# A change to a kernel

A Trainium2 kernel in raw Bass. Each change is traced through the code before it is run; then its result is given, and at the end why.

## The inputs

From the reference program:

~~~python
kernel_name = 'mk_adaln_ffn_d2_seqx_r8_a4c9dd'
~~~

The reference program's inputs, by name, type and shape:

~~~text
x: float32 [128, 32, 512]
itok_B_78_3631: int32 [128]
itok_B_3_7: int32 [128]
L0_cond_log_dt: float32 [32]
L0_cond_C: float32 [32, 64, 2]
L0_cond_log_A_real: float32 [32, 64]
L0_cond_A_imag: float32 [32, 64]
L0_cond_D: float32 [32]
L0_ffn_base_w: float32 [512, 512]
L0_ffn_base_b: float32 [512]
L0_ffn_A: float32 [64, 512]
L0_ffn_B: float32 [16, 512, 64]
L0_ffn_router_w: float32 [16, 512]
L1_cond_weight: float32 [8, 512, 512]
L1_ffn_weight: float32 [512, 512]
L1_ffn_bias: float32 [512]
L1_ffn_centroids: float32 [64, 512]
L1_ffn_assignments: int32 [512]
~~~

## The kernel

This version passes the check below. Parts that the changes do not touch are left out, as marked.

~~~python
import math
from contextlib import ExitStack
import concourse.bass as bass
from concourse import mybir
P = 128
B, H, L = 128, 32, 512
LB = L // P
NM = 64
E, R = 16, 64
AR = R + E
IDS = 8
C = 64
GH = 4
NG = H // GH
XB = 3
TB = 4
NT = B // TB + IDS - 1
TD = 6
TK = 3
NTD = 40
NS = -(-NT // TD)
PAIRS = NT // 3
XR = 6
DR = 4
RB = 6
FA, FB = 16, 32
KPITCH = L + P
SCALING = 0.5
MAGIC = 1.5 * 2.0 ** 23
TURN = 6.283185
DOTS = 6
NWT = LB + 1
PREP = [("expert", e) for e in range(E)] + [("ffn", k) for k in range(LB)] + [("centroids", 0)]
HW = L // 2 + AR // 2
REC = R + 1
PLACES = B * H + P
NQ = 2
LISTS = E
SB = 4
SLOTS = 80
NBATCH = SLOTS // SB
DL = 8
# ... lines 43 to 49 stand in the diff
RAW_AFTER = {1: 5, 3: 6, 5: 7}
KEPT = 12
# ... lines 52 to 58 stand in the diff
IDLE = 8
UNUSED = (96, 2000)
UNITS = [(GH * g, GH) for g in range(NG - 1)] + [(H - 4, 2), (H - 2, 2)]
NU = len(UNITS)
Y_LAST = H - 3
FILLS = [(1, 0), (8, 1), (8, 9)]
FILL = 17
SPARES = FILL * P
D_ROWS = NQ * B * H + SPARES + IDLE * P
REC_ROWS = LISTS * PLACES + IDLE * P
F32 = mybir.dt.float32
F32R = mybir.dt.float32r
I32 = mybir.dt.int32
BF16 = mybir.dt.bfloat16
U32 = mybir.dt.uint32
ALU = mybir.AluOpType
ACT = mybir.ActivationFunctionType
AX = mybir.AxisListType.X
def build(nc, x, lengths, adapter_ids, log_dt, ssm_c, log_a_real, a_imag, ssm_d, base_w, base_b,
          lora_a, lora_b, router_w, cond_w, ffn_w, ffn_bias, centroids, assignments, out):
    ctx = ExitStack()
    def sem(name):
        return ctx.enter_context(nc.semaphore(name))
    def alloc(stack, name, shape, dt=F32):
        return stack.enter_context(nc.sbuf_tensor(name, shape, dt))
    k_dram = nc.dram_tensor("k_rev", (2, H, KPITCH), F32, kind="Internal").ap()
    x1_dram = nc.dram_tensor("x1_base_sorted", (B * H, L), F32, kind="Internal").ap()
    d_dram = nc.dram_tensor("expert_deltas_sorted", (D_ROWS, L), F32, kind="Internal").ap()
    x1_tile = nc.dram_tensor("x1_by_tile", (NT, P, L), F32, kind="Internal").ap()
    rec_dram = nc.dram_tensor("gated_by_expert", (REC_ROWS, REC), F32, kind="Internal").ap()
    with ctx:
        ident = alloc(ctx, "ident", [P, P])
        ones_r = alloc(ctx, "ones_r", [P, P], F32R)
        tile_id = alloc(ctx, "tile_adapter", [1, NTD], I32)
        tile_src = alloc(ctx, "tile_of_part", [1, NTD], I32)
        sort_row = alloc(ctx, "sorted_row", [P, NG], U32)
        slot_off = alloc(ctx, "slot_threshold_added", [P, NTD])
        slot_row = alloc(ctx, "slot_out_row", [P, NTD], U32)
        after_blocks = ExitStack()
        bias_rows = alloc(after_blocks, "ffn_bias_hi_and_lo", [P, L], F32R)
        after_blocks.close()
        w_id = alloc(ctx, "cond_w", [P, LB, L])
        wide = alloc(ctx, "centroids_then_assignments", [P, L])
        l0 = ExitStack()
        scratch = ExitStack()
        flat = alloc(scratch, "setup", [P, 8 * 1024])
        scratch.close()
        bw = alloc(l0, "lora_b_hi_over_lo", [P, E, L], F32R)
        sk = [alloc(l0, f"hankel_{n}", [P, 2, L], F32R) for n in range(GH)]
        before_u = ExitStack()
        w_rev = alloc(before_u, "base_w_reversed", [P, LB, L])
        before_u.close()
        uT = [[alloc(l0, f"uT_{m}_{n}", [P, LB, B], F32R) for m in ("hi", "lo")] for n in range(2)]
        before_y = ExitStack()
        ctb = [alloc(before_y, f"merged_cT_{n}", [C, L])[:, :] for n in range(2)]
        before_y.close()
        yT = [[alloc(l0, f"yT_{m}_{n}", [P, LB, B], F32R) for m in ("hi", "lo")] for n in range(2)]
        b0_bc = alloc(l0, "base_b_bc", [P, L])
        xg = [alloc(l0, f"x_group_{n}", [P, GH, L]) for n in range(2)]
        iota_e = alloc(l0, "expert_marks", [P, E])
        rex = alloc(l0, "r_exp", [P, GH, E + 1])
        rsum = alloc(l0, "r_sum", [P, GH])
        rrest = alloc(l0, "r_rest", [P, GH, E])
        rtop = alloc(l0, "r_top", [P, NQ, GH])
        rmark = alloc(l0, "r_mark", [P, GH])
        rden = alloc(l0, "r_den", [P, GH])
        rw = alloc(l0, "r_weight", [P, GH, NQ])
        req = alloc(l0, "r_equal", [P, GH, E])
        roh = alloc(l0, "r_onehot", [P, GH, NQ, E], BF16)
        rcomb = alloc(l0, "r_either", [P, GH + 1, E], BF16)
        rsum2 = alloc(l0, "r_places_of_experts", [P, GH, E])
        rpos = alloc(l0, "r_place_terms", [P, GH, NQ, E])
        rplace = alloc(l0, "r_places", [P, GH * NQ])
        place_u = [alloc(l0, f"record_places_{n}", [P, GH * NQ], U32) for n in range(3)]
        level = alloc(l0, "places_taken", [P, E])
        level0 = alloc(l0, "places_first", [P, E])
        tri = alloc(l0, "tokens_ahead", [P, P], BF16)
        ones_b = alloc(l0, "ones_b", [P, P], BF16)
        row_id = alloc(l0, "delta_row_of_head", [P, H, NQ], I32)
        s_n = alloc(l0, "slot_counts", [P, E])
# ... lines 139 to 181 left out
        dl = [xg[n // GH][:, n % GH, :] for n in range(DL)]
# ... lines 183 to 298 left out
        last = ORDER[-1]
# ... lines 300 to 368 left out
        tb_ps = sem("slot_rows_in_psum")
        tb_rdy = sem("slot_rows_and_zero_rows_ready")
        s_pt = [sem(f"records_loaded_{n}") for n in range(PTS)]
        f_rdy = sem("fill_rows_ready")
        s_fill = sem("records_filled")
        tp_ps = sem("gatedT_in_psum")
        gh_rdy = sem("gatedT_hi")
        gl_rdy = sem("gatedT_lo")
        e_ps = sem("expert_in_psum")
        d_ev = sem("delta_ready")
        s_add = [sem(f"delta_added_{n}") for n in range(DL)]
        b_done = sem("base_added")
        x1_rdy = sem("x1_ready")
        x1_st = [sem(f"x1_stored_{n}") for n in range(XB)]
        s_fwl = sem("ffn_w_loaded")
        s_raw = [sem(f"cond_w_loaded_{n}") for n in range(4)]
        cw_hi = sem("cond_w_hi")
        cw_lo = sem("cond_w_lo")
        m_ps = sem("merged_in_psum")
        m_hi = sem("merged_hi")
        m_lo = sem("merged_lo")
        ct_mm = sem("merged_cT_in_psum")
        ct_ev = sem("merged_cT_evacuated")
        mc_ps = sem("merged_c_in_psum")
        mc_hi = sem("merged_c_hi")
        mc_ev = sem("merged_c_ready")
        s_l1c = sem("layer1_consts")
        s_xr = [sem(f"base_rows_loaded_{n}") for n in range(XR)]
        s_dr = [sem(f"deltas_loaded_{n}") for n in range(DR)]
        x1_sum = sem("x1_rows_ready")
        s_xst = [sem(f"x1_tile_stored_{n}") for n in range(XR)]
        xd_ps = sem("x1T_in_psum")
        xd_hi = sem("x1T_hi")
        xd_lo = sem("x1T_lo")
        dm_ps = sem("dots_in_psum")
        dt_half = sem("dots_halves_copied")
        dt_ev = sem("dots_evacuated")
        dt_sh = sem("dots_shifted_ready")
        dt_exp = sem("dots_exp_ready")
        cnt_ps = sem("hit_counts_in_psum")
        cs_rdy = sem("cluster_sel_ready")
        rs_ps = sem("row_sel_in_psum")
        s_rl = [sem(f"rows_loaded_{n}") for n in range(RB)]
        s_rk = [sem(f"rows_of_kept_loaded_{n}") for n in range(2)]
        ft_ps = sem("dense_in_psum")
        ft_ev = sem("dense_evacuated")
        br_rdy = sem("bias_rows_ready")
        ft_sel = sem("dense_selected")
        o_rdy = sem("out_tile_ready")
        k_rdy = sem("kept_out_tile_ready")
        s_kout = sem("kept_out_stored")
        s_out = [sem(f"out_stored_{n}") for n in range(RB)]
        block = ctx.enter_context(nc.Block())
        def weight_out(k, part):
            if k < LB:
                return wa[part][:, k, :, 0:L // 2]
            return wa[part][:, :, :, L // 2:HW]
        def weight_bank(k):
            return acc[k] if k < GH else wb[1]
        def weight_in_psum(k, cols):
            src = weight_bank(k)[:, 0:cols]
            if k < LB:
                return src.rearrange("p (h c) -> p h c", h=2)
            return src.rearrange("p (k h c) -> p k h c", k=LB, h=2)
        def prep_lows(t):
            return sum(kind != "centroids" for kind, n in PREP[:t])
        def x_buf(t):
            return t % XR if t < SHRINK else t % LB
        def d_buf(t):
            return t % DR if t < SHRINK else t % 2
        def turns(buf, t):
            return sum(buf(u) == buf(t) for u in range(t + 1))
        def next_user(buf, t):
            return [u for u in range(t + 1, NT) if buf(u) == buf(t)][0:1]
        def merged(m):
            return ORDER[m // LB], (m + 2 * (m >= NMERGE - LB)) % LB
        def merge_bank(m):
            return bb[m % 2][:, :] if m < NM2 else acc[m % LB]
        def centroid_bank(e):
            return wb[0][0:C, :] if e == 0 else acc[e - 1][0:C, :] if e < MC_FIRST else bb[0][0:C, :]
# ... lines 449 to 455 stand in the diff
            return MC_FIRST + sum(x < b for x in MC_BATCH)
        def merges_at(t):
            return [m for m in range(NM2, NMERGE) if MERGE_TURN[m] == t]
        class Chain:
            def __init__(self, eng, s, base=0):
                self.eng, self.s, self.base, self.n = eng, s, base, 0
                self.others = {}
            def after(self, ins, other=None):
                if other is not None:
                    self.others[other.name] = self.others.get(other.name, 0) + 1
                    ins.then_inc(other, 1)
                    self.eng.wait_ge(other, self.others[other.name])
                    return
                self.n += 1
                ins.then_inc(self.s, 1)
                self.eng.wait_ge(self.s, self.base + self.n)
        def load_x(sp, n, i, g):
            sp.dma_start(xg[n][:, i, :], x[:, bass.ds(GH * g + i, 1), :].rearrange("b h l -> b (h l)")
                         ).then_inc(s_x[n], 16)
        hankel = bass.AP(k_dram.tensor, 0, [[1, P], [H * KPITCH, 2], [KPITCH, H], [1, L]])
        def load_hankel(sp, g, i):
            src = hankel[:, :, bass.ds(GH * g + i, 1), :].rearrange("p s h l -> p s (h l)")
            sp.dma_start(sk[i][:, :, :].bitcast(F32), src).then_inc(s_sk[i], 16)
        def unit_buffer(u):
            return u % 2 if u < NU - 1 else 2
        def records_stored(n, u):
            return 16 * NQ * sum(UNITS[v][1] for v in range(n, u, 2))
        def records_ready(eng):
            eng.wait_ge(s_fill, 16 + 16 * len(FILLS))
            for n in range(2):
                eng.wait_ge(s_rec[n], records_stored(n, NU))
        rec_pages = rec_dram.rearrange("(t p) c -> t p c", p=P)
        def page_of(eng, s):
            return eng.value_load(page_row[0:1, s:s + 1], min_val=0, max_val=REC_ROWS // P - 1)
        def load_page(eng, s, page=None):
            if page is None:
                page = page_of(eng, s)
            eng.dma_start(pt[s // SB % PTS][:, s % SB, :], rec_pages[bass.ds(page, 1), :, :]
                          .rearrange("t p c -> (t p) c")).then_inc(s_pt[s // SB % PTS], 16)
        def twice(t):
            return bass.AP(t.tensor, 0, [[NM, H], [0, 2], [1, NM]])
        @block.sync
        def _(sp):
            sp.dma_start(c_raw, ssm_c).then_inc(s_par, 16)
            sp.dma_start(modes[:, 0, :], twice(log_a_real)).then_inc(s_par, 16)
            sp.dma_start(len_i, bass.AP(lengths.tensor, 0, [[0, P], [1, B]])).then_inc(s_db, 16)
            sp.dma_start(ids_ri, bass.AP(adapter_ids.tensor, 0, [[0, P], [1, B]])).then_inc(s_db, 16)
            sp.dma_start(ids_ci, adapter_ids.rearrange("(b a) -> b a", a=1)).then_inc(s_db, 16)
            sp.dma_start(w_id[:, :, :], base_w.rearrange("(a p) l -> p a l", p=P)).then_inc(s_w0l, 16)
            sp.dma_start(ar_raw[0:R, :], lora_a).then_inc(s_w0l, 16)
            sp.dma_start(ar_raw[R:AR, :], router_w).then_inc(s_w0l, 16)
            for i in range(GH):
                load_x(sp, 0, i, 0)
            sp.wait_ge(s_cst, 6)
            for n in range(2):
                dst0 = bass.AP(k_dram.tensor, n * H * KPITCH + L, [[KPITCH, H], [1, P]])
                sp.dma_start(dst0, k_zero).then_inc(s_kst, 16)
            sp.dma_start(d_in, ssm_d.rearrange("(a h) -> a h", a=1)).then_inc(s_db, 16)
            sp.dma_start(b0_bc[:, :], bass.AP(base_b.tensor, 0, [[0, P], [1, L]])).then_inc(s_db, 16)
            for a in range(4):
                sp.dma_start(b_raw[:, a, :, :], lora_b[:, P * a:P * a + P, :].rearrange("e p r -> p e r")
                             ).then_inc(s_bl, 16)
            cw = cond_w.rearrange("e (a p) k -> e p a k", p=P)
            sp.wait_ge(s_rev, 4)
            sp.dma_start(w_id[:, :, :], ffn_w.rearrange("(a p) o -> p a o", p=P)).then_inc(s_fwl, 16)
            sp.dma_start(cent_raw, centroids).then_inc(s_fwl, 16)
            for half in range(2):
                hs = slice(H // 2 * half, H // 2 * half + H // 2)
                for n in range(2):
                    sp.wait_ge((s_khi, s_klo)[n], half + 1)
                    dst = bass.AP(k_dram.tensor, (n * H + H // 2 * half) * KPITCH, [[FB, FA], [KPITCH, H // 2], [1, FB]])
                    sp.dma_start(dst, k_split[n][:, hs, :].bitcast(F32)).then_inc(s_kst, 16)
                if half == 0:
                    sp.wait_ge(s_kst, 64)
                    for i in range(GH):
                        load_hankel(sp, 0, i)
            sp.wait_ge(s_kst, 96)
            for g in (1, 2):
                for i in range(GH):
                    load_x(sp, g, i, g)
# ... lines 536 to 567 left out
            for b in range(NBATCH):
                if b >= PTS:
                    for s in range(SB * (b - PTS), SB * (b - PTS) + SB):
                        sp.wait_ge(s_add[s % DL], 16 * (s // DL + 1))
# ... lines 572 to 604 left out
            for n in range(DL):
                sp.wait_ge(s_add[n], 16 * len(range(n, SLOTS, DL)))
# ... lines 607 to 648 left out
        S = {name: small[:, k, :] for k, name in enumerate(
            "dt th nal tu tr t0 ea tnh sn sh em1 ei er1 t1 t2 den rden gr gi k1 k2 u32 r32 t32".split())}
        ear, aim = par[:, 0, :], par[:, 1, :]
        def pair(name):
            k = list(S).index(name)
# ... lines 654 to 659 left out
        def _(pool):
# ... lines 661 to 788 left out
            for s in range(SLOTS):
                b, j = s // SB, s % SB
                pool.wait_ge(d_ev, s + 1)
                to_row = pt[b % PTS][:, j, R:REC].bitcast(U32)
                g.indirect_dma_start(d_dram, bass.IndirectOffsetOnAxis(ap=to_row, axis=0), dl[s % DL],
                                     None, bounds_check=last_d, oob_is_err=True).then_inc(s_add[s % DL], 16)
# ... lines 795 to 823 left out
        def _(act):
# ... lines 825 to 927 left out
            def merged_high(m):
                act.wait_ge(m_ps, m + 1)
                e, k = merged(m)
                if m == NMERGE - 2:
                    act.wait_ge(xd_ps, SHRINK)
                    for t in (SHRINK - 2, SHRINK - 1):
# ... lines 934 to 951 left out
            for b in range(NBATCH):
                if b + 1 < NBATCH:
# ... lines 954 to 957 left out
                if b in MERGE_BATCH:
                    m = MERGE_BATCH.index(b)
# ... lines 960 to 964 left out
                if b + 4 < NBATCH:
                    if b >= 2:
                        for s in range(SB * (b - 2), SB * (b - 2) + SB):
                            act.wait_ge(s_add[s % DL], 16 * (s // DL + 1))
# ... lines 969 to 991 left out
            for p in range(PAIRS):
# ... lines 993 to 1013 left out
                if t == SHRINK:
# ... lines 1015 to 1023 left out
        def _(dve):
# ... lines 1025 to 1301 left out
                if 1 <= h <= len(PREP):
                    prepare_low(h - 1)
                if gr and i == 0:
                    routing_chosen(gr - 1)
                if gr and i == 1:
                    routing_records(gr - 1)
                    routing_places(gr - 1)
            head_out(H - 5)
            u_low(H - 2)
            y_mask(H - 3)
            routing_chosen(NU - 3, between=H - 3)
            routing_records(NU - 3)
            head_out(H - 4)
            y_mask(H - 2)
            u_low(H - 1)
            y_low(H - 2)
            routing_places(NU - 3)
            head_out(H - 3)
            y_mask(H - 1)
            routing_chosen(NU - 2, between=H - 1)
            head_out(H - 2)
            routing_records(NU - 2)
            routing_places(NU - 2)
            routing_chosen(NU - 1)
            head_out(H - 1)
            routing_places(NU - 1)
            routing_records(NU - 1)
            st = ch
            st.after(v.tensor_tensor(f_pr[:, :], f_sel[:, :], level[:, :], ALU.mult))
            st.after(v.reduce_sum(f_at[:, :], f_pr[:, :], AX))
            st.after(v.tensor_scalar(f_i[:, 0:1], f_at[:, :], 7.0, None, ALU.add))
            st.after(v.tensor_scalar(f_i[:, 1:2], f_i[:, 0:1], 3, None, ALU.arith_shift_right))
            st.after(v.tensor_copy(f_s[:, 1:2], f_i[:, 1:2]))
            st.after(v.tensor_scalar(f_end[:, :], f_s[:, 1:2], 8.0, None, ALU.mult))
            st.after(v.tensor_tensor(f_s[:, 0:1], f_at[:, :], f_add[:, :], ALU.add))
            st.after(v.tensor_tensor(f_end[:, :], f_s[:, 0:1], f_end[:, :], ALU.is_ge))
            st.after(v.scalar_tensor_tensor(f_row[:, 0:1], f_end[:, :], 2.0 ** 20, f_s[:, 0:1], ALU.mult, ALU.add))
            st.after(v.tensor_tensor(f_row[:, 1:2], f_s[:, 1:2], f_add[:, :], ALU.add))
            v.scalar_tensor_tensor(f_row[:, 2:3], f_s[:, 1:2], 8.0, f_add[:, :], ALU.add, ALU.add).then_inc(f_rdy, 1)
            st.after(v.tensor_tensor(s_n[:, :], level[:, :], level0[:, :], ALU.subtract))
            st.after(v.tensor_scalar(s_ni[:, :], s_n[:, :], float(P - 1), None, ALU.add))
            st.after(v.tensor_scalar(s_ni[:, :], s_ni[:, :], 7, None, ALU.arith_shift_right))
            st.after(v.tensor_copy(s_pages[:, :], s_ni[:, :]))
            st.after(v.tensor_tensor(s_pr[:, :, :], s_tri[:, :, :], s_pages[:, :].rearrange("p (o e) -> p o e", o=1)
                                     .broadcast_to([P, E, E]), ALU.mult))
            st.after(v.reduce_sum(s_first[:, :], s_pr[:, :, :], AX))
            st.after(v.tensor_tensor(s_end[:, :], s_first[:, :], s_pages[:, :], ALU.add))
            st.after(v.tensor_scalar(s_oh[:, :], s_end[:, :], s_num[:, 0:1], None, ALU.is_gt))
            st.after(v.scalar_tensor_tensor(s_oh[:, :], s_first[:, :], s_num[:, 0:1], s_oh[:, :], ALU.is_le, ALU.mult))
            st.after(v.tensor_scalar(s_at[:, :], s_first[:, :], -1.0, s_num[:, 0:1], ALU.mult, ALU.add))
            st.after(v.tensor_tensor(s_w[:, 0, 0:E], s_at[:, :], s_page0[:, :], ALU.add))
            st.after(v.tensor_tensor(s_w[:, 0, 0:E], s_w[:, 0, 0:E], s_oh[:, :], ALU.mult))
            st.after(v.tensor_tensor(s_w[:, 1, 0:E], s_e[:, :], s_oh[:, :], ALU.mult))
            st.after(v.tensor_scalar(s_w[:, 0, E:E + 1], s_end[:, E - 1:E], s_num[:, 0:1], s_idle[:, 0:1],
                                     ALU.is_le, ALU.mult))
            v.reduce_sum(s_tab[:, :], s_w[:, :, :], AX).then_inc(tb_ev, 1)
            def centroids_low(e):
                dve.wait_ge(mc_hi, e + 1)
                v.tensor_tensor(mc[:, e, :, C:2 * C], bb[1][:, 0:LB * C].rearrange("p (k c) -> p k c", k=LB),
                                mc[:, e, :, 0:C].bitcast(F32), ALU.subtract).then_inc(mc_ev, 1)
            centroids_low(0)
            dve.wait_ge(tb_ps, 1)
            v.tensor_copy(page_row[:, :], wb[0][0:1, 0:P]).then_inc(tb_rdy, 1)
            v.tensor_copy(exp_row[:, :], wb[0][0:1, P:2 * P]).then_inc(tb_rdy, 1)
            for e in range(1, MC_FIRST):
                centroids_low(e)
            def gated_low(b):
                dve.wait_ge(gh_rdy, 2 * b + 2)
                v.tensor_tensor(gl[b % 2][0:R, :], wb[b % 2][0:R, :], gh[b % 2][0:R, :].bitcast(F32), ALU.subtract
                                ).then_inc(gl_rdy, 1)
            def delta_out(s):
                b, j = s // SB, s % SB
                dve.wait_ge(e_ps, s + 1)
                if s >= DL:
                    dve.wait_ge(s_add[s % DL], 16 * (s // DL))
                v.tensor_tensor(dl[s % DL], acc[j], b0_bc[:, :], ALU.add).then_inc(d_ev, 1)
            def split_low(m):
                dve.wait_ge(cw_hi, m + 1)
                v.tensor_tensor(w_sp[m % 2][1][:, :, :], w_blk[m % 2], w_sp[m % 2][0][:, :, :].bitcast(F32),
                                ALU.subtract).then_inc(cw_lo, 1)
# ... lines 1382 to 1387 stand in the diff
                                ).then_inc(m_lo, 1)
            for n in range(2):
                v.memset(gl[n][R:P, :].bitcast(F32), 0.0).then_inc(tb_rdy, 1)
            gated_low(0)
            for n in range(XB):
                dve.wait_ge(x1_st[n], 16 * len(range(n, NG, XB)))
            for b in range(NBATCH):
                if b + 1 < NBATCH:
                    gated_low(b + 1)
                if b == 0:
                    for m in range(2):
                        split_low(m)
                for j in range(SB):
                    delta_out(SB * b + j)
                    if b in MERGE_BATCH and j == 0:
                        merged_low(MERGE_BATCH.index(b))
                    if b in MERGE_BATCH and j == 1:
                        split_low(MERGE_BATCH.index(b) + 2)
                if b in MC_BATCH:
                    centroids_low(MC_BATCH[b])
            def x_low(t):
                dve.wait_ge(xd_hi, t + 1)
                v.tensor_tensor(xts[t % 2][1][:, :, :], wb[t % 2][:, :].rearrange("p (k b) -> p k b", k=LB),
                                xts[t % 2][0][:, :, :].bitcast(F32), ALU.subtract).then_inc(xd_lo, 1)
            def dots_evacuated(p):
                dve.wait_ge(dm_ps, TK * p + TK)
                if p % 2 == 0 and p:
                    dve.wait_ge(dt_exp, p // 2)
                to = dots[:, TK * (p % 2):TK * (p % 2) + TK, :]
                halves = bb[p % 2][:, 0:2 * C * TK].rearrange("p (t m c) -> p t m c", t=TK, m=2)
                v.tensor_copy(to, halves[:, :, 1, :]).then_inc(dt_half, 1)
                dve.wait_ge(dt_half, p + 1)
                v.tensor_tensor(to, to, halves[:, :, 0, :], ALU.add).then_inc(dt_ev, 1)
            def dots_part(st, part):
                ch = Chain(dve, s_dn, DOTS * st + (0, 1, 3, 4, 5)[part])
                n = min(TD, NT - TD * st)
                tiles = slice(TD * st, TD * st + n)
                ts = slice(0, n)
                def per_tile(t):
                    return t.rearrange("p (t o) -> p t o", o=1).broadcast_to([P, n, C])
                if part == 0:
                    dve.wait_ge(dt_ev, 2 + 2 * st + n // TK)
                    ch.after(v.reduce_max(dmax[:, ts], dots[:, ts, :], AX))
                    v.tensor_tensor(dots[:, ts, :], dots[:, ts, :], per_tile(dmax[:, ts]), ALU.subtract
                                    ).then_inc(dt_sh, 1)
                elif part == 1:
                    dve.wait_ge(dt_exp, st + 1)
                    ch.after(v.reduce_sum(dsum[:, ts], dexp[:, ts, :], AX))
                    ch.after(v.scalar_tensor_tensor(dthr[:, ts], dsum[:, ts], 0.01, slot_off[:, tiles],
                                                    ALU.mult, ALU.add))
                elif part == 2:
                    ch.after(v.tensor_tensor(hits[:, ts, :], dexp[:, ts, :], per_tile(dthr[:, ts]), ALU.is_gt))
                elif part == 3:
                    ch.after(v.reduce_max(query[:, tiles], hits[:, ts, :], AX))
                else:
                    ch.after(v.tensor_tensor(hitmax[:, ts, :], hitmax[:, ts, :], hits[:, ts, :], ALU.max))
            def split_after(m):
                if m + 2 < NMERGE:
                    split_low(m + 2)
            def bias_zero():
                dve.wait_ge(cw_lo, NMERGE)
                v.memset(bias_rows[:, :].bitcast(F32), 0.0).then_inc(br_rdy, 1)
            def bias_low():
                dve.wait_ge(br_rdy, 3)
                v.tensor_tensor(bias_rows[32:33, :], b1_bc[32:33, :], bias_rows[32:33, :].bitcast(F32), ALU.subtract
                                ).then_inc(br_rdy, 1)
            for m in merges_at(-1):
                merged_low(m)
                split_after(m)
            x_low(0)
            for p in range(PAIRS):
                t = 3 * p
                ms = merges_at(t)
                st = (p - 1) // 2 - (p % 2)
                if t == NP:
                    bias_low()
                x_low(t + 1)
                if p > 2 and p % 2:
                    dots_part(st, 1)
                if p:
# ... lines 1468 to 1487 left out
                if t == SHRINK:
# ... lines 1489 to 1532 left out
        def _(pe):
# ... lines 1534 to 1723 left out
            def transpose_gated(b):
                pe.wait_ge(s_pt[b % PTS], 16 * SB * (b // PTS + 1))
                if b >= 2:
                    pe.wait_ge(gl_rdy, b - 1)
                for j in range(SB):
                    last = nc.tensor.transpose(wb[b % 2][0:R, P * j:P * j + P], pt[b % PTS][:, j, 0:R], ident[:, :])
# ... lines 1730 to 1749 left out
            for b in range(NBATCH):
                if 0 < b < NBATCH - 1:
                    transpose_gated(b + 1)
                filled = b in MERGE_BATCH or b in MC_BATCH
                if b in MERGE_BATCH:
                    merge(MERGE_BATCH.index(b), mc_before(b))
                if b in MC_BATCH:
                    centroids(MC_BATCH[b], merges_before(b))
                coming = experts_of(b + 1) if filled and b + 1 < NBATCH else None
# ... lines 1759 to 1763 left out
                if not filled and b + 1 < NBATCH:
# ... lines 1765 to 1770 left out
            def transpose_x1(t):
# ... lines 1772 to 1778 left out
                if t == 0:
                    pe.wait_ge(gl_rdy, NBATCH)
# ... lines 1781 to 1821 left out
            pe.wait_ge(d_ev, SLOTS)
# ... lines 1823 to 1903 left out
~~~

## The check

Each version is built for the chip and then run in the instruction-level simulator with its race detector on. The run must end, and the outputs must be finite and agree with the reference within bounds. A version can fail by a data race, a semaphore race, a deadlock, NaN or inf, wrong values, a read of memory that it has not written, or a refusal by the build. The simulator fills memory that was never written with NaN and refuses most reads of bytes that still belong to an earlier tile.

## Change 1, to the kernel above

~~~diff
--- before.py
+++ after.py
@@ -43,7 +43,7 @@
 PTS = 6
 NMERGE = LB * IDS
 ORDER = (4, 5, 6, 7, 0, 1, 2, 3)
-MERGE_BATCH = [2, 3, 5, 6, 8, 9] + list(range(11, 17))
+MERGE_BATCH = [2, 3, 5, 6, 8, 9] + list(range(11, NBATCH))
 NM2 = len(MERGE_BATCH)
 MC_FIRST = 4
 MC_BATCH = {1: 4, 4: 5, 7: 6, 10: 7}
@@ -52,7 +52,7 @@
 NP = NT - KEPT
 SHRINK = 24
 FRONT = 5
-MERGE_TRIPLE = [0, 0, 1, 1, 2, 3, 3, 4, 5, 6, 7] + [SHRINK // 3] * 4
+MERGE_TRIPLE = [0, 1, 2, 3, 4, 5, 6, 7] + [SHRINK // 3] * 4
 MERGE_TILE = [-1] * FRONT + [3 * p for p in MERGE_TRIPLE]
 MERGE_TURN = [None] * NM2 + MERGE_TILE
 assert len(MERGE_TURN) == NMERGE
@@ -449,7 +449,7 @@
         def block_turn(m):
             return m - NM2 - 6 if m < NM2 + FRONT + 4 else MERGE_TURN[m - 4] + 4
         def block_batch(m):
-            return PTS - 1 if m < 4 else MERGE_BATCH[m - 4] + 5
+            return PTS - 1 if m < 4 else min(MERGE_BATCH[m - 4] + 5, NBATCH - 1)
         def merges_before(b):
             return sum(x < b for x in MERGE_BATCH)
         def mc_before(b):
@@ -1382,6 +1382,9 @@
             def merged_low(m):
                 dve.wait_ge(m_hi, m + 1)
                 e, k = merged(m)
+                if ORDER[m // LB] == 0 and k == 1:
+                    for n in range(DL):
+                        dve.wait_ge(s_add[n], 16 * len(range(n, SLOTS, DL)))
                 if m == NMERGE - LB:
                     dve.wait_ge(x1_sum, SHRINK)
                 v.tensor_tensor(mw[1][:, e, k, :], merge_bank(m), mw[0][:, e, k, :].bitcast(F32), ALU.subtract
~~~

### Trace

1. The hunks, in order.
 - `MERGE_BATCH` ends at `range(11, NBATCH)`. It touches `NM2`, banks `bb`/`acc`, and the batch loops of PE, ACT and DVE.
 - `MERGE_TRIPLE` loses three entries, which touches `MERGE_TURN`.
 - `block_batch` is capped at `NBATCH - 1`, which touches the raw `cond_w` loads.
 - `merged_low` gains DVE waits on all eight `s_add[n]` for one block.

2. Counts. `NBATCH` = 80/4 = 20. `MERGE_BATCH` goes from 12 entries to 6 + 9 = 15. `MERGE_TILE` is 5 + 8 + 4 = 17, and 15 + 17 = 32 = `NMERGE`, so the printed assert holds. Merges 12, 13, 14 now run in batches 17, 18, 19; merges 15 to 19 run at turn -1; 20 to 27 run at t = 0, 3, ..., 21; 28 to 31 stay at t = 24.

3. Do splits keep pace with merges? In batch 17 DVE runs `merged_low(12)` and `split_low(14)`; in batch 19 `merged_low(14)` and `split_low(16)`. Turn -1 then gives splits 17 to 21, t = 0 gives 22, t = 24 gives 30 and 31. Every split occurs once and in order, so the `cw_lo` counts still climb to 32.

4. Are raw blocks requested in time? `block_turn` for m = 19 to 23 is m - 21: block 21 has turn 0 and is split at turn -1. Before, the last block split at turn -1 was 18, with 18 - 18 = 0, the same offset. Block 24 gets `MERGE_TURN[20] + 4` = 4 and is split at t = 6. Block 28 gets 12 + 4 = 16, split at 18; block 31 gets 21 + 4 = 25, split at t = 24, and the old table gave 25 and 24 too. The loop that issues these loads is left out.

5. Does the cap make a circular wait? m = 13 has 14 + 5 = 19; m = 14, 15, 16 were 20, 21, 22 and become 19. Reusing a slot for block 16 would need split 14, which DVE issues in batch 17. That does not need batch 19's records. The exact range of m is unseen; no cycle shows.

6. PSUM banks. m = 12, 13, 14 use `bb[0]`, `bb[1]`, `bb[0]`. The last centroid user of `bb[0]` is batch 10. m = 15 to 19 use `acc[3], acc[0], acc[1], acc[2], acc[3]`, which delta outputs read until slot 79. The printed `pe.wait_ge(d_ev, SLOTS)` stands after the PE batch loop; whether merge 15 follows it is in unseen lines, though the turn -1 merges already used `acc` before. Dots reuse `bb` later, behind unseen PE waits.

7. Does PE handle a filled batch 19? `coming` becomes `None` by `b + 1 < NBATCH`, and `transpose_gated` stops at b = 18. No batch 20 is indexed by the printed lines.

8. SBUF. Which live bytes can early merges hit? `merged(17)` is `ORDER[4]` = 0, k = 1, now at turn -1 instead of t = 0. The new condition selects exactly m = 17. From the allocation order, `bw` is 32 KiB, `sk` 16, `uT` 8, `yT` 8, then `b0_bc` 2, then `xg` 16. If the two 64 KiB halves of `mw` start at `bw`, the low half starts on `b0_bc`, and [0, 1] starts on `xg`, which is `dl[0]`. That placement is inferred, since the `mw` line is left out, but it matches the guard.

9. Under that placement, low block [0, 0] covers `b0_bc`, read by earlier `delta_out` on DVE; `merged_low` waits for `m_hi`, which likely stands behind PE's `pe.wait_ge(d_ev, SLOTS)`. Blocks 17, 18, 19 cover `dl[0..2]`, read by Pool's scatters. The wait is 16 * 10 = 160 on each `s_add`, the full count, so every scatter has landed. High blocks of expert 0 cover `bw`; ACT writes them after `m_ps`, behind the expert matmuls on PE, which complete in program order. Expert 7's high blocks cover `yT`, dead by batch 17.

10. Can the new wait hang? Pool needs `d_ev` up to 80, and DVE issued all of those before turn -1. Record indices come from `pt`, already loaded. No increment depends on merge 17, and nothing else increments `s_add`. The wait is met.

11. What lies under expert 7's low blocks is unseen; that is the remaining risk, along with the raw-load loop. The riskiest visible access is the low write of merge 17 over `dl`, closed by `dve.wait_ge(s_add[n], 16 * len(range(n, SLOTS, DL)))`. The forecast is a pass, with a data race as the next possibility.

Verdict before the run: it passes the check (chance of passing: 77 in 100).

### Result

The version passed the check.

## Why change 1 passed

A near version failed with a data race:

~~~text
RaceCondition: Single-core race (core 0)
WRITE(merged_w_lo) without proper synchronization with prior op READ(x_group_0) that updates delta_added_0 to 160, but this WRITE only waited on delta_added_0 >= 144. The prior op is SDMA packets on SWDGE queue 0 (qPoolDynamic) engines 0,1,2,3,4,5,6,7,8,9,10,11,12,13,14,15 (#148 on engine 0).
[cut]
~~~

From that version to this one:

~~~diff
--- before.py
+++ after.py
@@ -1383,4 +1383,7 @@
                 dve.wait_ge(m_hi, m + 1)
                 e, k = merged(m)
+                if ORDER[m // LB] == 0 and k == 1:
+                    for n in range(DL):
+                        dve.wait_ge(s_add[n], 16 * len(range(n, SLOTS, DL)))
                 if m == NMERGE - LB:
                     dve.wait_ge(x1_sum, SHRINK)
~~~

The easiest place to break was merge 17. `merged(17)` gives expert 0, k = 1. The longer `MERGE_BATCH` and shorter `MERGE_TRIPLE` move its turn from 0 to -1, so DVE writes that low block before `x_low(0)`.

The message shows that `merged_w_lo` overlaps `x_group_0`, whose first row is `dl[0]`. Pool's indirect DMA for slot 72 may still be reading that row. DVE's own knowledge stopped at `delta_out(72)`, which waits for 16 * 9 = 144; slot 72's scatter brings `delta_added_0` to 160. Those are the message's two numbers.

The near version lacked only the guard. Here `dve.wait_ge(s_add[n], 16 * len(range(n, SLOTS, DL)))` asks 160 of all eight semaphores before the first block over `dl`, and later low blocks follow on DVE.

The rule comes from the message: the write must be ordered after the scatter's read. The DMA page says that only the full count means the data has landed. In the starting kernel, `x_low(0)` stood before merge 17 on DVE, and SP waits on every `s_add` before left-out loads; that chain is the likely protection. The wait cannot hang, because all 80 `d_ev` increments are issued earlier on DVE.

The trace in hindsight. The forecast was right. Step 9 decided it: 160 on each `s_add` before block 17. The message confirms step 8's inferred overlap at `dl[0]`.

Step 5 is false in "were 20, 21, 22" for m = 16: the old `MERGE_BATCH` had 12 entries, so `MERGE_BATCH[12]` and a value of 22 did not exist; only the new list without the cap gives 22.

Steps 4, 5, 6 and 11 left raw loads, PE waits and expert 7's low bytes to unseen lines. The simulator pass settles these doubts for the checker, not for a chip.

To carry over. When a merge moves earlier across a phase boundary, find which old buffers its destination overlays. Check that the writing engine waits, itself or through a chain of semaphores, for the last DMA that reads them, not only for the slot's previous reuse.
